# A change to a kernel

A Trainium2 kernel in raw Bass. Each change is traced through the code before it is run; then its result is given, and at the end why.

## The inputs

From the reference program:

~~~python
kernel_name = 'mk_xattn_ffn_d1_seqx_r4_99e47b'
~~~

The reference program's inputs, by name, type and shape:

~~~text
x: float32 [8, 512, 256]
ctx_512: float32 [8, 1024, 128]
L0_xattn_Wk: float32 [256, 256]
L0_xattn_bk: float32 [256]
L0_xattn_Wq: float32 [256, 256]
L0_xattn_bq: float32 [256]
L0_xattn_Wv: float32 [256, 256]
L0_xattn_bv: float32 [256]
L0_xattn_Wck: float32 [128, 256]
L0_xattn_bck: float32 [256]
L0_xattn_Wcq: float32 [256, 256]
L0_xattn_bcq: float32 [256]
L0_xattn_Wcv: float32 [128, 256]
L0_xattn_bcv: float32 [256]
L0_xattn_Wp: float32 [256, 256]
L0_xattn_bp: float32 [256]
L0_ffn_gate_w: float32 [8, 256]
L0_ffn_ln_gamma: float32 [256]
L0_ffn_ln_beta: float32 [256]
L0_ffn_fc1s: float32 [8, 1024, 256]
L0_ffn_b1s: float32 [8, 1024]
L0_ffn_fc2s: float32 [8, 256, 1024]
L0_ffn_b2s: float32 [8, 256]
~~~

## The kernel

This version passes the check below. Parts that the changes do not touch are left out, as marked.

~~~python
import itertools
from collections import namedtuple
from contextlib import ExitStack
import concourse.bass as bass
from concourse import mybir
F32 = mybir.dt.float32
F32R = mybir.dt.float32r
BF16 = mybir.dt.bfloat16
I32 = mybir.dt.int32
U32 = mybir.dt.uint32
ALU = mybir.AluOpType
ACT = mybir.ActivationFunctionType
AX = mybir.AxisListType
P = 128
H, D = 16, 16
UH = 4
UNITS = H // UH
# ... lines 18 to 20 left out
SHIFT_ROWS = 2
SIDES = 2
SIDE = P // SIDES
MAX_ROWS = SIDE - SHIFT_ROWS
# ... lines 25 to 28 left out
CROSS_IT = 8
ITS = 12
A_PER_IT = 4
N_A = ITS * A_PER_IT
N_EXP = UH * ITS
SCORE_BANKS = 3
RING = 4
BANKS = SCORE_BANKS + RING
HALF_PIECES = ("q", "qc", "k", "kc0", "kc1")
V_PIECES = ("v", "vc0", "vc1")
OUT_PIECES = ("out_cross", "out_self")
PROJ_PIECES = ("proj0", "proj1")
LATER = ("yT0", "yT1", *PROJ_PIECES, "zT0", "zT1", "gate")
# ... lines 42 to 59 stand in the diff
        return not (last and g == UNITS - 1)
    if name in OUT_PIECES:
        return not (first and g == 0)
    if name in LATER or (name in V_PIECES and half == 1):
        return not first
    return not last
def pieces(first, last):
    return [(g, i, name, half) for (g, i), names in sorted(PLAN.items()) for name, half in names
            if exists(name, half, g, first, last)]
def pieces_at(first, last, g, i):
    return [piece for piece in pieces(first, last) if piece[:2] == (g, i)]
PROLOGUE = (("y0T0", 0), ("y0T1", 0), *((n, 0) for n in HALF_PIECES),
            *((n, 0) for n in V_PIECES),
            *((n, 1) for n in V_PIECES), *((n, 1) for n in HALF_PIECES), ("shift", 0))
ALONE = PROLOGUE.index(("qc", 1))
UNWEIGHTED = 2
PIECE_EVERY = 5
def piece_beside(a):
    n = ALONE + a // PIECE_EVERY
    return n if a >= 0 and a % PIECE_EVERY == 0 and n < len(PROLOGUE) - 1 else None
EPILOGUE = (("out_cross", 0), ("out_self", 0), ("yT0", 0), ("yT1", 0), ("proj0", 0), ("proj1", 0), ("zT0", 0),
            ("zT1", 0), ("gate", 0))
def is_copied(name):
    return not (name in COL or name == "shift" or name in OUT_PIECES or name in PROJ_PIECES)
Piece = namedtuple("Piece", "name half of unit number copies")
def copies(names):
# ... lines 86 to 92 stand in the diff
        n = n + count([p[2] for p in pieces(True, False)]) + (b - 1) * count([p[2] for p in pieces(False, False)])
    return n
def batch_piece(b, first, last, g, i, name, half):
# ... lines 96 to 104 stand in the diff
def find_piece(b, first, last, name, half=0):
# ... lines 106 to 112 stand in the diff
def score_turns():
    order = []
    for g in range(UNITS):
        for i in range(ITS):
# ... lines 117 to 119 left out
    return order + [None] * (-len(order) % SCORE_BANKS)
def ring_turns():
    order = []
    for g in range(UNITS):
        for i in range(ITS):
            order += [("max", g, i, 0), ("max", g, i, 1)]
            order += [("piece", *p) for p in pieces_at(False, False, g, i) if by_vector(p[2])]
            order += [("max", g, i, 2), ("max", g, i, 3)]
# ... lines 128 to 138 stand in the diff
def user_before(turns, banks, turn, first, last):
    k = turns.index(turn) - banks
    while k >= 0 and not used(turns[k], first, last):
        k -= banks
    if k >= 0:
        return turns[k], True
    k += len(turns)
    while turns[k] is None:
# ... lines 147 to 164 stand in the diff
def head_place(h):
    return SIDE * (h % SIDES), h // SIDES
def attention(nc, x, ctx_in, w, z_rows, out, parts_dram, shift_dram, s_all):
    B, T, C = x.shape
    CC, TC = ctx_in.shape[1:]
    KT = C // P
    NT = T // P
    NC_T = TC // P
    E = w["fc1s"].shape[0]
    assert T == 512 and C == 2 * P and CC == P and NC_T == CROSS_IT and NT + CROSS_IT == ITS
    with ExitStack() as stack:
# ... lines 176 to 181 left out
        q_stack = sb("q_stack", [P, UNITS, UH // SIDES, Q_COLS], F32R)
        k_stack = sb("k_stack", [P, UNITS, UH // SIDES, K_COLS], F32R)
        probs = sb("probs", [P, 4, 2, T])
        parts = sb("parts", [P, 2, Q_COLS + K_COLS], F32R)
        x_sb = sb("x_sb", [P, NT, C])
        y0T = sb("y0T", [P, KT, T])
# ... lines 188 to 197 left out
        u_sb = sb("u_sb", [P, 2, T])
        y_sb = sb("y_sb", [P, NT, C])
        y_add = sb("y_add", [P, NT, UH, D])
# ... lines 201 to 210 left out
        ident = sb("ident", [P, P])
# ... lines 212 to 215 left out
        row_max = sb("row_max", [P, 2, UH, 2, NT])
        pool_idle = sb("pool_idle", [P, 17])
        dve_idle = sb("dve_idle", [P, 1])
        shift = sb("shift", [2 * UH * NT, 2, P], F32R)
        bank_ps = ps("bank_ps", [P, BANKS, T])
# ... lines 221 to 232 left out
        slot_in = [sem(f"slot_in{s}") for s in range(UNITS)]
        shift_high = sem("shift_high"); shift_low = sem("shift_low")
        maxin_ready = sem("maxin_ready")
        max_done = sem("max_done"); diagonal_seen = sem("diagonal_seen")
        rowmax_done = sem("rowmax_done")
        shift_out = sem("shift_out")
        shift_in = [sem(f"shift_in{s}") for s in range(UNITS)]
        scores_ready = sem("scores_ready")
        exp_done = sem("exp_done")
# ... lines 242 to 245 left out
        y_part = sem("y_part"); y_done = sem("y_done")
# ... lines 247 to 267 left out
        def bank_of(turn):
            if turn[0] == "max" or turn[0] == "piece" and by_vector(turn[3]):
                return bank_ps[:, SCORE_BANKS + RING_TURNS.index(turn) % RING]
            return bank_ps[:, SCORE_TURNS.index(turn) % SCORE_BANKS]
        def prologue_bank(n):
            return bank_ps[:, n % BANKS if n < ALONE else n % SCORE_BANKS]
        def epilogue_bank(n):
            return bank_ps[:, n % SCORE_BANKS]
        FILL = 16 * 2 * len(Q_PART) * SIDES
# ... lines 277 to 281 left out
        def _(sp):
# ... lines 283 to 300 left out
            def store_parts(piece, stacked=None):
                name, hf = piece.name, piece.half
                a, e = COL[name]
                sp.wait_ge(*freed(piece))
                if stacked is not None and name == HALF_PIECES[0]:
                    for slot in (2 * hf, 2 * hf + 1):
# ... lines 307 to 313 stand in the diff
                    .rearrange("(h s d) n -> s d h n", s=SIDES, d=D)
                for r in range(len(Q_PART)):
                    for side in range(SIDES):
                        rows = slice(SIDE * side + D * r, SIDE * side + D * r + D)
                        sp.dma_start(q_stack[rows, slot].bitcast(F32), heads(Q_PART[r], 0, Q_COLS)[side])\
                            .then_inc(slot_in[slot], 16)
                        sp.dma_start(k_stack[rows, slot].bitcast(F32), heads(K_PART[r], Q_COLS, Q_COLS + K_COLS)[side])\
                            .then_inc(slot_in[slot], 16)
            def put_shift(slot, number):
                sp.wait_ge(shift_low, number + 1)
                sp.dma_start(shift_dram[slot % 2].rearrange("t (r q) -> r t q", q=P), shift[:].bitcast(F32))\
                    .then_inc(shift_out, 16)
                sp.wait_ge(shift_out, 16 * number + 16)
                rows = shift_dram[slot % 2].rearrange("t (h s n) -> s t h n", s=SIDES, n=Q_COLS)
                for side in range(SIDES):
                    sp.dma_start(q_stack[SIDE * side + MAX_ROWS:SIDE * side + SIDE, slot].bitcast(F32), rows[side])\
                        .then_inc(shift_in[slot], 16)
# ... lines 331 to 338 left out
            def load_residual(n):
                sp.dma_start(x1[:], tokens(x, n)).then_inc(xr_in, 16)
            def batch(b, first, last, more):
# ... lines 342 to 377 stand in the diff
                    load_residual(b)
            load_tokens(0)
            load_context(0)
            load_weights()
            sp.wait_ge(*freed(prologue_piece(PROLOGUE.index(("y0T1", 0)))))
# ... lines 383 to 385 left out
            for side in range(SIDES):
                rows = k_stack[SIDE * side + MAX_ROWS:SIDE * side + SIDE].rearrange("p s h n -> p (s h n)").bitcast(F32)
                sp.dma_start(rows.rearrange("p (c n) -> p c n", n=T),
                             ones_row[0:SHIFT_ROWS].unsqueeze(1).broadcast_to(
                                 [SHIFT_ROWS, UNITS * UH // SIDES * K_COLS // T, T])).then_inc(ones_in, 16)
            for hf in range(2):
                for name in HALF_PIECES:
                    store_parts(prologue_piece(PROLOGUE.index((name, hf))))
                fill(2 * hf, hf + 1)
                fill(2 * hf + 1, hf + 1)
            put_shift(0, 0)
# ... lines 397 to 403 left out
        def score_span(i):
            if i < CROSS_IT:
                return 0, T, T + i * P
            return (i - CROSS_IT) * P, 0, (i - CROSS_IT) * P
        @block.tensor
        def _(pe):
            def score_pair(b, g, i, p, first, last):
                u = UNITS * b + g
                if i == 0 and p == 0:
                    pe.wait_ge(shift_in[g], 32 * b + 32)
                q0, qc, kc = score_span(i)
                for side in (1, 0):
                    turn = ("score", g, i, p, side)
                    bank_free(b, first, last, turn)
                    base, pair = head_place(2 * p + side)
                    pe.matmul(bank_of(turn)[:, q0:T], k_stack[base:base + SIDE, g, pair, kc:kc + P],
                              q_stack[base:base + SIDE, g, pair, qc + q0:qc + T], start=True, stop=True)\
                        .then_inc(scores_ready, 1)
            def values(b, g, i):
                u = UNITS * b + g
                if i < CROSS_IT:
# ... lines 425 to 431 stand in the diff
                for h in range(UH):
                    mm = pe.matmul(out_ps[32 * h:32 * h + 32, q0:T], v[:, g // 2, kt, g % 2 * UH + h, :],
                                   probs[:, i % 2 * 2 + h // 2, h % 2, q0:T],
                                   start=kt == 0, stop=i in (CROSS_IT - 1, ITS - 1))
                mm.then_inc(pv_done, 1)
            def max_input(b, g, a, bank):
                kind, h, qt, chunk = MAX_ORDER[a]
                if a == 0:
                    pe.wait_ge(slot_in[g], FILL * b + FILL)
                if kind == "cross":
                    qc, k0, n = T + qt * P, T + chunk * T, T
# ... lines 443 to 451 stand in the diff
                return mm
            def product(dst, pairs):
                for n, (lhs, rhs) in enumerate(pairs):
                    mm = pe.matmul(dst, lhs, rhs, start=n == 0, stop=n == len(pairs) - 1)
                return mm
            def piece(piece, bank):
                name, hf, b, unit = piece.name, piece.half, piece.of, piece.unit
                c = int(name[-1]) if name[-1].isdigit() else 0
                cols = slice(hf * P, hf * P + P)
# ... lines 461 to 467 stand in the diff
                    mm = transpose4(bank, [u_sb[:, s, t * P:(t + 1) * P] for t in range(NT)])
                elif name in ("yT0", "yT1"):
                    pe.wait_ge(y_done, UNITS * b + UNITS)
                    mm = transpose4(bank, [y_sb[:, t, c * P:(c + 1) * P] for t in range(NT)])
                elif name in ("proj0", "proj1"):
                    for t in (0, 1):
                        tok = slice((2 * c + t) * P, (2 * c + t + 1) * P)
                        mm = product(bank[:, t * C:(t + 1) * C], [(yT[:, k, tok], w_p[:, k, :]) for k in range(KT)])
                elif name in ("zT0", "zT1"):
                    pe.wait_ge(ln_done[1], b + 1)
                    mm = transpose4(bank, [z_sb[:, t, c * P:(c + 1) * P] for t in range(NT)])
                elif name == "gate":
                    for t in range(NT):
                        mm = product(bank[:, t * E:(t + 1) * E],
                                     [(zT[:, k, t * P:(t + 1) * P], gateT[:, k, :]) for k in range(KT)])
                elif name in ("y0T0", "y0T1"):
                    pe.wait_ge(ln_done[0], b + 1)
                    mm = transpose4(bank, [x_sb[:, t, c * P:(c + 1) * P] for t in range(NT)])
                elif name in ("q", "qc", "k"):
                    wt = {"q": w_q, "qc": w_cq, "k": w_k}[name]
                    mm = product(bank[:], [(wt[:, k, cols], y0T[:, k, :]) for k in range(KT)])
                elif name in ("kc0", "kc1"):
                    pe.wait_ge(c_in, 16 * b + 16)
                    mm = product(bank[:], [(w_ck[:, cols], ctxT[:, c * T:(c + 1) * T])])
                elif name == "v":
                    for t in range(NT):
                        mm = product(bank[:, t * P:(t + 1) * P],
                                     [(y0T[:, k, t * P:(t + 1) * P], w_v[:, k, cols]) for k in range(KT)])
                elif name in ("vc0", "vc1"):
                    for t in range(NT):
                        tok = slice((NT * c + t) * P, (NT * c + t + 1) * P)
                        mm = product(bank[:, t * P:(t + 1) * P], [(ctxT[:, tok], w_cv[:, cols])])
                mm.then_inc(piece_full, 1)
            def bank_free(b, first, last, turn):
                ring = turn[0] == "max" or turn[0] == "piece" and by_vector(turn[3])
                turns, banks = (RING_TURNS, RING) if ring else (SCORE_TURNS, SCORE_BANKS)
                user, same = user_before(turns, banks, turn, first, last)
                if not same and first and not ring:
# ... lines 506 to 527 stand in the diff
                        maxima(1)
                        for at in pieces_at(first, last, g, i):
                            bank_free(b, first, last, ("piece", *at))
                            if at[2:] == ("q", 0):
                                pe.wait_ge(*freed(find_piece(b, first, last, "y0T1")))
                            elif at[2] == "proj0":
                                pe.wait_ge(*freed(find_piece(b, first, last, "yT1")))
                            elif at[2] == "gate":
                                pe.wait_ge(*freed(find_piece(b, first, last, "zT1")))
                            piece(batch_piece(b, first, last, *at), bank_of(("piece", *at)))
                        maxima(2)
                        score_pair(b, g, i, 1, first, last)
# ... lines 540 to 551 stand in the diff
                        piece(prologue_piece(n), prologue_bank(n))
            def prologue_freed():
                pe.wait_ge(*freed(prologue_piece(PROLOGUE.index(("vc1", 1)))))
                pe.wait_ge(*freed(prologue_piece(max(n for n in range(len(PROLOGUE) - 1) if n < ALONE
                                                     and PROLOGUE[n][0] in COL))))
            pe.wait_ge(consts, 1)
            for n in range(ALONE):
                if n == UNWEIGHTED:
                    pe.wait_ge(weights_in, LOADS)
                    pe.wait_ge(*freed(prologue_piece(n - 1)))
                if n >= BANKS:
# ... lines 563 to 573 stand in the diff
            for b in range(1, B - 1):
                batch(b, False, False)
            batch(B - 1, False, True)
            values(B - 1, UNITS - 1, ITS - 1)
            pe.wait_ge(exp_done, N_EXP * UNITS * B)
            for n, (name, _) in enumerate(EPILOGUE):
                if n >= SCORE_BANKS:
                    pe.wait_ge(*freed(epilogue_piece(B - 1, n - SCORE_BANKS)))
                if name == "proj0":
                    pe.wait_ge(*freed(epilogue_piece(B - 1, EPILOGUE.index(("yT1", 0)))))
                elif name == "gate":
                    pe.wait_ge(*freed(epilogue_piece(B - 1, EPILOGUE.index(("zT1", 0)))))
                piece(epilogue_piece(B - 1, n), epilogue_bank(n))
        @block.scalar
        def _(act):
# ... lines 589 to 595 stand in the diff
                    nc.scalar.activation(probs[:, i % 2 * 2 + p, side, q0:T],
                                         bank_of(("score", g, i, p, side))[:, q0:T], ACT.Exp, scale=SCALE)\
                        .then_inc(exp_done, 1)
# ... lines 599 to 605 stand in the diff
                nc.scalar.copy(u_sb[:, s, :], out_ps[:]).then_inc(u_ready, 1)
            def piece(piece, bank):
                name, hf, unit = piece.name, piece.half, piece.unit
                c = int(name[-1]) if name[-1].isdigit() else 0
                if by_vector(name):
                    return
                act.wait_ge(piece_full, piece.number + 1)
                if name == "shift":
                    act.wait_ge(shift_out, 16 * unit)
                    nc.scalar.mul(shift[:, 0, :], bank[0:2 * UH * NT, 0:P], -1.0).then_inc(shift_high, 1)
                elif name in ("yT0", "yT1"):
                    nc.scalar.activation(yT[:, c, :], bank[:], ACT.Identity, bias=bias_v[:, 2, c:c + 1])\
                        .then_inc(copied, 1)
                elif name in ("zT0", "zT1", "y0T0", "y0T1"):
                    dst = (y0T if name[0] == "y" else zT)[:, c, :]
                    nc.scalar.copy(dst, bank[:]).then_inc(copied, 1)
                elif name == "gate":
                    nc.scalar.activation(th[:].rearrange("p t e -> p (t e)"), bank[:, 0:NT * E], ACT.Tanh)\
                        .then_inc(copied, 1)
# ... lines 625 to 631 stand in the diff
                else:
                    v = (v_self if name == "v" else v_cross)[:, hf, NT * c:NT * c + NT, :, 0:D]
                    nc.scalar.copy(v, bank[:].rearrange("p (t h d) -> p t h d", t=NT, d=D)).then_inc(copied, 1)
            def batch(b, first, last):
                for g in range(UNITS):
                    for i in range(ITS):
                        exp_pair(b, g, i, 0)
                        for at in pieces_at(first, last, g, i):
                            piece(batch_piece(b, first, last, *at), bank_of(("piece", *at)))
# ... lines 641 to 643 left out
                        elif i == 0 and not first:
                            copy_out(b - 1, UNITS - 1, 1)
                        elif i == CROSS_IT:
                            copy_out(b, g, 0)
            for n in range(len(PROLOGUE)):
# ... lines 649 to 651 left out
                piece(prologue_piece(n), prologue_bank(n))
# ... lines 653 to 656 left out
            copy_out(B - 1, UNITS - 1, 1)
            for n in range(len(EPILOGUE)):
                piece(epilogue_piece(B - 1, n), epilogue_bank(n))
        @block.vector
        def _(dve):
# ... lines 662 to 668 stand in the diff
                       else row_max[:, g % 2, h, 0, qt:qt + 1])
                dve.wait_ge(maxin_ready, N_A * u + a + 1)
                if kind == "cross":
                    nc.vector.tensor_reduce(dst, bank[:, 0:n], AX.X, ALU.max).then_inc(max_done, 1)
                else:
                    dve.sem_inc(diagonal_seen, 1)
                    nc.vector.tensor_tensor_reduce(masked[:, a % 2, 0:n], bank[:, 0:n], causal[:, T - n:T], 1.0, LOWEST,
                                                   ALU.add, ALU.max, dst).then_inc(max_done, 1)
            def finish_maxima(b, g):
                u = UNITS * b + g
                dve.wait_ge(max_done, N_A * u + N_A)
                nc.vector.tensor_reduce(row_max[:, g % 2, :, 1, :], chunk_max[:].rearrange("p (h t) c -> p h t c", h=UH),
                                        AX.X, ALU.max).then_inc(rowmax_done, 1)
# ... lines 682 to 690 left out
            def added(piece, bank):
                name, b, unit = piece.name, piece.of, piece.unit
# ... lines 693 to 703 stand in the diff
                    dve.wait_ge(rden_done, 2 * unit + s + 1)
                    nc.vector.tensor_tensor(y, sums[:, :, :, 0:D], rden[:, s].unsqueeze(3).broadcast_to([P, NT, UH, D]),
                                            ALU.mult).then_inc(y_part, 1)
                else:
                    c = PROJ_PIECES.index(name)
                    dve.wait_ge(xb_done, b + 1)
                    rows = x1[:, 2 * c:2 * c + 2, :].rearrange("p t c -> p (t c)")
                    nc.vector.tensor_tensor(rows, bank[:], rows, ALU.add).then_inc(proj_added, 1)
# ... lines 712 to 714 left out
            def low_half(piece, bank):
                name, hf = piece.name, piece.half
                a, e = COL[name]
                dve.wait_ge(high_done, number_of(piece) + 1)
                nc.vector.scalar_tensor_tensor(
                    out=parts[:, 1, a:e], in0=bank[:], scalar=bias[:, BIAS[name], hf:hf + 1],
                    in1=parts[:, 0, a:e], op0=ALU.add, op1=ALU.subtract).then_inc(low_done, 1)
            def low_shift(piece, bank):
                dve.wait_ge(shift_high, piece.unit + 1)
                nc.vector.scalar_tensor_tensor(
                    out=shift[:, 1, :], in0=bank[0:2 * UH * NT, 0:P], scalar=-1.0, in1=shift[:, 0, :],
# ... lines 726 to 733 left out
            def piece(piece, bank):
                if by_vector(piece.name):
                    added(piece, bank)
                elif piece.name in COL:
                    low_half(piece, bank)
                elif piece.name == "shift":
                    low_shift(piece, bank)
                elif piece.name == "gate":
# ... lines 742 to 764 stand in the diff
            nc.vector.memset(ones_row[:], 1.0).then_inc(ones_set, 1)
            dve.wait_ge(weights_in, LOADS)
            nc.vector.tensor_tensor(bias_v[:, 2, :], bias_v[:, 0, :], bias_v[:, 1, :], ALU.add).then_inc(v_bias_done, 1)
# ... lines 768 to 783 stand in the diff
            batch(MORE, False, False, False)
            batch(B - 1, False, True, False)
            for n in range(len(EPILOGUE)):
                piece(epilogue_piece(B - 1, n), epilogue_bank(n))
        @block.gpsimd
        def _(pool):
# ... lines 790 to 812 left out
            def second_norm(n):
                normalize(1, lambda t: z_sb[:, t, 0:C], lambda t: x1[:, t, :], n + 1)
# ... lines 815 to 821 stand in the diff
            def mask(b, g, i):
                q0 = score_span(i)[0]
                for p in range(2):
                    pool.wait_ge(exp_done, N_EXP * (UNITS * b + g) + UH * i + 2 * p + 2)
                    hold()
                    tile = probs[:, i % 2 * 2 + p, :, q0:q0 + P]
                    nc.gpsimd.affine_select(out=tile, in_=tile, pattern=[[0, 2], [1, P]], compare_op=ALU.is_ge,
                                            fill=0.0, base=0, channel_multiplier=-1).then_inc(mask_done, 1)
            def batch(b, first, last, more):
                for g in range(UNITS):
                    for i in range(ITS):
                        if i >= CROSS_IT:
                            mask(b, g, i)
                        for at in pieces_at(first, last, g, i):
                            if at[2] == "out_self":
                                add_heads(batch_piece(b, first, last, *at))
                        if (g, i) == (3, 4) and more:
                            normalize(0, lambda t: x_sb[:, t, :], lambda t: x_sb[:, t, :], b + 3)
                        if (g, i) == (0, 1) and first:
# ... lines 841 to 847 stand in the diff
            nc.gpsimd.memset(minus_half[:], -0.5)
            nc.gpsimd.memset(pool_idle[:], 0.0).then_inc(pool_set, 1)
            pool.wait_ge(pool_set, 1)
            nc.gpsimd.affine_select(out=ident[:], in_=ident[:], compare_op=ALU.not_equal, fill=1.0, base=0,
                                    pattern=[[-1, P]], channel_multiplier=1).then_inc(consts, 1)
            nc.gpsimd.affine_select(out=causal[:, T - P:T], in_=causal[:, T - P:T], compare_op=ALU.is_ge, fill=NEG,
                                    base=0, pattern=[[-1, P]], channel_multiplier=1).then_inc(consts, 1)
# ... lines 855 to 857 left out
            nc.gpsimd.memset(k_stack[:].bitcast(F32), 0.0).then_inc(stacks_clear, 1)
# ... lines 859 to 863 left out
            add_heads(epilogue_piece(B - 1, EPILOGUE.index(("out_self", 0))))
            residual(B - 1)
            second_norm(B - 1)
def feed_forward(nc, w, z_rows, out, s_all):
    E, C, F = w["fc1s"].shape
# ... lines 869 to 878 left out
    with ExitStack() as stack:
# ... lines 880 to 898 left out
        ident = sb("ff_ident", [P, P])
# ... lines 900 to 931 left out
        rstd_step = sem("ff_rstd_step"); y_done = sem("ff_y_done")
# ... lines 933 to 938 left out
        def _(sp):
# ... lines 940 to 964 left out
        def _(pe):
            def item_y(e, k):
# ... lines 967 to 969 left out
                pe.wait_ge(y_done, e + 1)
# ... lines 971 to 1027 left out
        def _(act):
# ... lines 1029 to 1038 left out
        def _(dve):
# ... lines 1040 to 1096 left out
            def normalize(e):
# ... lines 1098 to 1101 left out
                nz.then_inc(y_done, 1)
# ... lines 1103 to 1210 left out
        def _(pool):
# ... lines 1212 to 1266 left out
def list_tiles(f, tiles=32):
# ... lines 1268 to 1294 left out
def program(nc, x, ctx_in, w, out, z_rows=None):
    B, T, C = x.shape
# ... lines 1297 to 1304 left out
~~~

## The check

Each version is built for the chip and then run in the instruction-level simulator with its race detector on. The run must end, and the outputs must be finite and agree with the reference within bounds. A version can fail by a data race, a semaphore race, a deadlock, NaN or inf, wrong values, a read of memory that it has not written, or a refusal by the build. The simulator fills memory that was never written with NaN and refuses most reads of bytes that still belong to an earlier tile.

## Change 1, to the kernel above

~~~diff
--- before.py
+++ after.py
@@ -42,18 +42,18 @@
 COL = {"q": (0, 512), "qc": (512, 1024), "k": (1024, 1536), "kc0": (1536, 2048), "kc1": (2048, 2560)}
 BIAS = {"q": 0, "qc": 1, "k": 2, "kc0": 3, "kc1": 3}
 Q_COLS, K_COLS = 1024, 1536
+LEAD = N_A + 20
 PLAN = {
-    (0, 0): (("shift", 0),), (0, 1): (("v", 1),), (0, 3): (("vc0", 1),), (0, 4): (("out_cross", 0),),
-    (0, 5): (("out_self", 0),), (0, 7): (("vc1", 1),), (0, 8): (("y0T0", 0),), (0, 9): (("y0T1", 0),),
-    (0, 10): (("q", 0),), (0, 11): (("qc", 0),),
-    (1, 0): (("shift", 0),), (1, 1): (("k", 0),), (1, 2): (("kc0", 0),), (1, 4): (("kc1", 0),),
-    (1, 5): (("yT0", 0),), (1, 6): (("yT1", 0),), (1, 8): (("out_cross", 0),), (1, 9): (("out_self", 0),),
-    (1, 11): (("q", 1),),
-    (2, 0): (("shift", 0),), (2, 1): (("qc", 1),), (2, 3): (("k", 1),), (2, 5): (("out_cross", 0),),
-    (2, 6): (("out_self", 0),), (2, 8): (("kc0", 1),), (2, 9): (("proj0", 0),), (2, 11): (("proj1", 0),),
-    (3, 0): (("shift", 0),), (3, 1): (("kc1", 1),), (3, 2): (("v", 0),), (3, 4): (("vc0", 0),),
-    (3, 5): (("out_cross", 0),), (3, 6): (("out_self", 0),), (3, 7): (("vc1", 0),), (3, 8): (("zT0", 0),),
-    (3, 9): (("zT1", 0),), (3, 10): (("gate", 0),),
+    (0, 1): (("v", 1),), (0, 2): (("out_cross", 0),), (0, 3): (("out_self", 0),), (0, 4): (("vc0", 1),),
+    (0, 5): (("vc1", 1),), (0, 6): (("yT0", 0),), (0, 7): (("yT1", 0),), (0, 8): (("shift", 0),),
+    (0, 9): (("y0T0", 0), ("y0T1", 0)), (0, 11): (("q", 0),),
+    (1, 0): (("qc", 0),), (1, 2): (("k", 0),), (1, 4): (("out_cross", 0),), (1, 5): (("out_self", 0),),
+    (1, 6): (("kc0", 0),), (1, 7): (("kc1", 0),), (1, 8): (("shift", 0),), (1, 10): (("proj0", 0),),
+    (2, 0): (("proj1", 0),), (2, 2): (("q", 1),), (2, 4): (("out_cross", 0),), (2, 5): (("out_self", 0),),
+    (2, 6): (("vc0", 0),), (2, 8): (("shift", 0),), (2, 9): (("qc", 1),), (2, 11): (("k", 1),),
+    (3, 0): (("kc0", 1),), (3, 1): (("kc1", 1),), (3, 2): (("v", 0),), (3, 4): (("out_cross", 0),),
+    (3, 5): (("out_self", 0),), (3, 6): (("vc1", 0),), (3, 7): (("zT0", 0),), (3, 8): (("shift", 0), ("zT1", 0)),
+    (3, 10): (("gate", 0),),
 }
 def exists(name, half, g, first, last):
     if name == "shift":
@@ -86,7 +86,7 @@
     return sum(is_copied(name) for name in names)
 def prologue_piece(n):
     name, half = PROLOGUE[n]
-    return Piece(name, half, 0, Unit(0, 0), n, copies([name for name, _ in PROLOGUE[:n + 1]]))
+    return Piece(name, half, 0, 0, n, copies([name for name, _ in PROLOGUE[:n + 1]]))
 def earlier(b, first, count):
     n = count([name for name, _ in PROLOGUE])
     if not first:
@@ -96,9 +96,9 @@
     done = pieces(first, last)
     names = [p[2] for p in done[:done.index((g, i, name, half)) + 1]]
     if name == "shift":
-        unit = Unit(b, g + 1) if g < UNITS - 1 else Unit(b + 1, 0)
+        unit = UNITS * b + g + 1
     else:
-        unit = Unit(b, g - 1) if g else Unit(b - 1, UNITS - 1)
+        unit = UNITS * b + g - 1
     of = b - 1 if name in LATER else b if name in V_PIECES and half == 1 else b + 1
     return Piece(name, half, of, unit, earlier(b, first, len) + len(names) - 1,
                  earlier(b, first, copies) + copies(names))
@@ -106,7 +106,7 @@
     return batch_piece(b, first, last, *next(p for p in pieces(first, last) if p[2:] == (name, half)))
 def epilogue_piece(b, n):
     names = [*(p[2] for p in pieces(False, True)), *(name for name, _ in EPILOGUE[:n + 1])]
-    return Piece(*EPILOGUE[n], b, Unit(b, UNITS - 1), earlier(b, False, len) + len(names) - 1,
+    return Piece(*EPILOGUE[n], b, UNITS * b + UNITS - 1, earlier(b, False, len) + len(names) - 1,
                  earlier(b, False, copies) + copies(names))
 def by_vector(name):
     return name in OUT_PIECES or name in PROJ_PIECES
@@ -128,11 +128,14 @@
     return order + [None] * (-len(order) % RING)
 SCORE_TURNS, RING_TURNS = score_turns(), ring_turns()
 RING_LEAD = -sum(turn is None for turn in RING_TURNS) % RING
+def max_place(b, g, i, n):
+    s = N_A * (UNITS * b + g) + A_PER_IT * i + n + LEAD
+    return s // N_A, s % N_A
 def used(turn, first, last):
     if turn is None:
         return False
     if turn[0] == "max":
-        return not (last and turn[1] >= 2)
+        return not (last and max_place(0, *turn[1:])[0] >= UNITS)
     if turn[0] == "piece":
         return exists(turn[3], turn[4], turn[1], first, last)
     return True
@@ -147,18 +150,6 @@
         k -= banks
     assert turns[k][0] != "piece"
     return turns[k], False
-class Unit:
-    def __init__(self, b, g):
-        self.b, self.g = b, g
-    def __radd__(self, n):
-        return n + UNITS * self.b + self.g
-    __add__ = __radd__
-    def __rmul__(self, n):
-        return n * UNITS * self.b + n * self.g
-def unit_parity(unit):
-    return unit.g % 2
-def unit_group(unit):
-    return unit.g
 MAX_ORDER = [(kind, SIDES * pair + side, t, chunk)
              for pair in range(UH // SIDES) for t in range(4)
              for kind, chunk in (("cross", 0), ("cross", 1), ("self", 0)) for side in range(SIDES)]
@@ -307,7 +298,9 @@
                         sp.wait_ge(slot_in[slot], stacked)
                 sp.dma_start(parts_dram[hf, :, :, a:e].rearrange("t c n -> c t n"), parts[:, :, a:e].bitcast(F32))\
                     .then_inc(parts_out, 16)
-            def fill(slot, halves):
+            def fill(slot, halves, scores=None):
+                if scores is not None:
+                    sp.wait_ge(scores_ready, scores)
                 hf, at = slot // 2, slot % 2 * UH * D
                 sp.wait_ge(parts_out, PARTS * halves)
                 heads = lambda part, a, e: parts_dram[hf, part, at:at + UH * D, a:e]\
@@ -342,36 +335,30 @@
                 def project(names, hf):
                     for name in names:
                         store_parts(find_piece(b, first, last, name, hf), FILL * b + FILL)
-                put_shift(1, 4 * b + 1)
                 if first:
                     load_residual(b)
                 else:
-                    sp.wait_ge(scores_ready, N_EXP * (4 * b))
-                    fill(3, 2 * b + 2)
+                    fill(3, 2 * b + 2, N_EXP * (4 * b))
                 if not last:
                     sp.wait_ge(*freed(find_piece(b, first, last, "vc1", 1) if not first
                                       else prologue_piece(PROLOGUE.index(("kc1", 1)))))
                     load_context(b + 1)
+                put_shift(1, 4 * b + 1)
                 if more:
                     sp.wait_ge(*freed(find_piece(b, first, last, "y0T1")))
                     load_tokens(b + 2)
                 if not last:
-                    project(("q", "qc"), 0)
+                    project(("q", "qc", "k", "kc0", "kc1"), 0)
                 put_shift(2, 4 * b + 2)
                 if not last:
-                    project(("k", "kc0", "kc1"), 0)
-                    sp.wait_ge(scores_ready, N_EXP * (4 * b + 1))
-                    fill(0, 2 * b + 3)
+                    fill(0, 2 * b + 3, N_EXP * (4 * b + 1))
+                    fill(1, 2 * b + 3, N_EXP * (4 * b + 2))
                     project(("q",), 1)
                 put_shift(3, 4 * b + 3)
                 if not last:
-                    sp.wait_ge(scores_ready, N_EXP * (4 * b + 2))
-                    fill(1, 2 * b + 3)
-                    project(("qc", "k", "kc0"), 1)
+                    project(("qc", "k", "kc0", "kc1"), 1)
+                    fill(2, 2 * b + 4, N_EXP * (4 * b + 3))
                     put_shift(0, 4 * b + 4)
-                    project(("kc1",), 1)
-                    sp.wait_ge(scores_ready, N_EXP * (4 * b + 3))
-                    fill(2, 2 * b + 4)
                 if not first:
                     store_results(b - 1, b)
                     stored(b)
@@ -425,7 +412,7 @@
                     pe.wait_ge(exp_done, N_EXP * u + UH * i + UH)
                 else:
                     pe.wait_ge(mask_done, 2 * NT * u + 2 * (i - CROSS_IT) + 2)
-                if i in (0, CROSS_IT) and not (isinstance(b, int) and u == 0 and i == 0):
+                if i in (0, CROSS_IT) and (u > 0 or i > 0):
                     pe.wait_ge(u_ready, 2 * u + (i > 0))
                 q0 = score_span(i)[0]
                 v, kt = (v_cross, i) if i < CROSS_IT else (v_self, i - CROSS_IT)
@@ -443,9 +430,8 @@
                 else:
                     qc, k0, n = qt * P, 0, (qt + 1) * P
                 base, pair = head_place(h)
-                pe.matmul(bank[:, 0:n], q_stack[base:base + MAX_ROWS, g, pair, qc:qc + P],
-                          k_stack[base:base + MAX_ROWS, g, pair, k0:k0 + n], start=True, stop=True)\
-                    .then_inc(maxin_ready, 1)
+                return pe.matmul(bank[:, 0:n], q_stack[base:base + MAX_ROWS, g, pair, qc:qc + P],
+                                 k_stack[base:base + MAX_ROWS, g, pair, k0:k0 + n], start=True, stop=True)
             def transpose4(bank, sources):
                 for n, src in enumerate(sources):
                     mm = pe.transpose(bank[:, n * P:(n + 1) * P], src, ident[:])
@@ -461,7 +447,7 @@
                 if name == "shift":
                     pe.wait_ge(rowmax_done, unit + 1)
                     mm = pe.transpose(bank[0:2 * UH * NT, 0:P],
-                                      row_max[:, unit_parity(unit)].rearrange("p h s t -> p (h s t)"), ident[:])
+                                      row_max[:, unit % 2].rearrange("p h s t -> p (h s t)"), ident[:])
                 elif name in ("out_cross", "out_self"):
                     s = int(name == "out_self")
                     pe.wait_ge(u_ready, 2 * unit + s + 1)
@@ -506,22 +492,24 @@
                     return
                 back = 0 if same else UNITS
                 if user[0] == "max":
-                    _, g, i, n = user
-                    pe.wait_ge(max_done, N_A * (UNITS * b + g + 2 - back) + A_PER_IT * i + n + 1)
+                    u, a = max_place(b, *user[1:])
+                    pe.wait_ge(max_done, N_A * (u - back) + a + 1)
                 elif user[0] == "score":
                     _, g, i, p, side = user
-                    pe.wait_ge(exp_done, N_EXP * (UNITS * b) + N_EXP * (g - back) + UH * i + 2 * p + 2 - side)
+                    pe.wait_ge(exp_done, N_EXP * (UNITS * b + g - back) + UH * i + 2 * p + 2 - side)
                 else:
                     pe.wait_ge(*freed(batch_piece(b, first, last, *user[1:])))
             def batch(b, first, last):
                 for g in range(UNITS):
                     for i in range(ITS):
-                        ahead = not (last and g >= 2)
-                        to = (b, g + 2) if g < 2 else (b + 1, g - 2)
                         def maxima(n):
-                            if ahead:
-                                bank_free(b, first, last, ("max", g, i, n))
-                                max_input(*to, A_PER_IT * i + n, bank_of(("max", g, i, n)))
+                            turn = ("max", g, i, n)
+                            bank_free(b, first, last, turn)
+                            if used(turn, first, last):
+                                u, a = max_place(b, g, i, n)
+                                max_input(u // UNITS, u % UNITS, a, bank_of(turn)).then_inc(maxin_ready, 1)
+                            else:
+                                max_input(b, g, A_PER_IT * i + n, bank_of(turn))
                         before = (b, g, i - 1) if i else (b, g - 1, ITS - 1) if g else (b - 1, UNITS - 1, ITS - 1)
                         maxima(0)
                         score_pair(b, g, i, 0, first, last)
@@ -540,12 +528,13 @@
                         maxima(3)
                         if not (first and g == 0 and i == 0):
                             values(*before)
-            def prologue_maxima(g, beside):
-                for a in range(N_A):
-                    if N_A * g + a >= RING:
-                        pe.wait_ge(max_done, N_A * g + a - RING + 1)
-                    max_input(0, g, a, bank_ps[:, SCORE_BANKS + (a + RING_LEAD) % RING])
-                    n = piece_beside(a) if beside else None
+            def prologue_maxima(start, stop):
+                for s in range(start, stop):
+                    if s >= RING:
+                        pe.wait_ge(max_done, s - RING + 1)
+                    max_input(0, s // N_A, s % N_A, bank_ps[:, SCORE_BANKS + (s + RING_LEAD) % RING])\
+                        .then_inc(maxin_ready, 1)
+                    n = piece_beside(s)
                     if n is not None:
                         if n >= ALONE + SCORE_BANKS:
                             pe.wait_ge(*freed(prologue_piece(n - SCORE_BANKS)))
@@ -563,11 +552,11 @@
                     pe.wait_ge(*freed(prologue_piece(n - BANKS)))
                 piece(prologue_piece(n), prologue_bank(n))
             prologue_freed()
-            prologue_maxima(0, True)
+            prologue_maxima(0, N_A)
             n = len(PROLOGUE) - 1
             pe.wait_ge(*freed(prologue_piece(n - 1)))
             piece(prologue_piece(n), prologue_bank(n))
-            prologue_maxima(1, False)
+            prologue_maxima(N_A, LEAD)
             pe.wait_ge(*freed(prologue_piece(n)))
             pe.wait_ge(ones_in, 16 * SIDES)
             batch(0, True, False)
@@ -589,7 +578,7 @@
             def exp_pair(b, g, i, p):
                 u = UNITS * b + g
                 q0 = score_span(i)[0]
-                if not (isinstance(b, int) and u == 0 and i < 2):
+                if u > 0 or i >= 2:
                     act.wait_ge(pv_done, ITS * u + i - 1)
                 for side in (1, 0):
                     act.wait_ge(scores_ready, N_EXP * u + UH * i + 2 * p + 2 - side)
@@ -599,7 +588,7 @@
             def copy_out(b, g, s):
                 u = UNITS * b + g
                 act.wait_ge(pv_done, ITS * u + (ITS if s else CROSS_IT))
-                if s == 0 and not (isinstance(b, int) and u == 0):
+                if s == 0 and u > 0:
                     act.wait_ge(y_part, 2 * u - 1)
                 elif s == 1:
                     act.wait_ge(y_part, 2 * u)
@@ -625,7 +614,7 @@
                 elif name in COL:
                     a, e = COL[name]
                     halves = 2 * piece.of + hf
-                    if not (isinstance(halves, int) and halves == 0):
+                    if halves > 0:
                         act.wait_ge(parts_out, PARTS * halves)
                     nc.scalar.activation(parts[:, 0, a:e], bank[:], ACT.Identity,
                                          bias=bias[:, BIAS[name], hf:hf + 1]).then_inc(high_done, 1)
@@ -662,7 +651,7 @@
             def maximum(b, g, a, bank):
                 u = UNITS * b + g
                 kind, h, qt, chunk = MAX_ORDER[a]
-                if a == 0 and not (isinstance(u, int) and u == 0):
+                if a == 0 and u > 0:
                     dve.wait_ge(rowmax_done, u)
                 n = T if kind == "cross" else (qt + 1) * P
                 dst = (chunk_max[:, h * NT + qt, chunk:chunk + 1] if kind == "cross"
@@ -693,11 +682,11 @@
                 dve.wait_ge(piece_full, piece.number + 1)
                 if name in OUT_PIECES:
                     s = OUT_PIECES.index(name)
-                    g = unit_group(unit)
+                    g = unit % UNITS
                     sums = bank[:].rearrange("p (t h d) -> p t h d", t=NT, h=UH)
                     nc.vector.reciprocal(rden[:, s], sums[:, :, :, D]).then_inc(rden_done, 1)
                     if s:
-                        dve.wait_ge(y_done, unit + 0)
+                        dve.wait_ge(y_done, unit)
                         y = y_add[:]
                     else:
                         y = y_sb[:, :, g * UH * D:(g + 1) * UH * D].rearrange("p t (h d) -> p t h d", h=UH)
@@ -742,23 +731,23 @@
                     expert_weights(piece)
             def batch(b, first, last, more):
                 for g in range(UNITS):
-                    ahead = not (last and g >= 2)
-                    to = (b, g + 2) if g < 2 else (b + 1, g - 2)
                     for i in range(ITS):
                         for n in range(A_PER_IT):
+                            turn = ("max", g, i, n)
                             if n == 2:
                                 for at in pieces_at(first, last, g, i):
                                     piece(batch_piece(b, first, last, *at), bank_of(("piece", *at)))
-                            if ahead:
-                                maximum(*to, A_PER_IT * i + n, bank_of(("max", g, i, n)))
+                            if used(turn, first, last):
+                                u, a = max_place(b, g, i, n)
+                                maximum(u // UNITS, u % UNITS, a, bank_of(turn))
+                                if a == N_A - 1:
+                                    finish_maxima(u // UNITS, u % UNITS)
                         if (g, i) == (3, 2) and more:
                             dve.wait_ge(x_in, 16 * b + 48)
                             norm_stats(0, lambda t: x_sb[:, t, :], b + 3)
                         if (g, i) == (0, 0) and first:
                             dve.wait_ge(x_in, 32)
                             norm_stats(0, lambda t: x_sb[:, t, :], 2)
-                    if ahead:
-                        finish_maxima(*to)
             nc.vector.memset(q_stack[:].bitcast(F32), 0.0).then_inc(stacks_clear, 1)
             dve.wait_ge(x_in, 16)
             norm_stats(0, lambda t: x_sb[:, t, :], 1)
@@ -768,16 +757,14 @@
             dve.wait_ge(consts, 2)
             for n in range(ALONE):
                 piece(prologue_piece(n), prologue_bank(n))
-            for a in range(N_A):
-                maximum(0, 0, a, bank_ps[:, SCORE_BANKS + (a + RING_LEAD) % RING])
-                n = piece_beside(a)
+            for s in range(LEAD):
+                maximum(0, s // N_A, s % N_A, bank_ps[:, SCORE_BANKS + (s + RING_LEAD) % RING])
+                n = piece_beside(s)
                 if n is not None:
                     piece(prologue_piece(n), prologue_bank(n))
-            finish_maxima(0, 0)
-            piece(prologue_piece(len(PROLOGUE) - 1), prologue_bank(len(PROLOGUE) - 1))
-            for a in range(N_A):
-                maximum(0, 1, a, bank_ps[:, SCORE_BANKS + (a + RING_LEAD) % RING])
-            finish_maxima(0, 1)
+                if s == N_A - 1:
+                    finish_maxima(0, 0)
+                    piece(prologue_piece(len(PROLOGUE) - 1), prologue_bank(len(PROLOGUE) - 1))
             batch(0, True, False, True)
             for b in range(1, MORE):
                 batch(b, False, False, True)
@@ -815,7 +802,7 @@
                 pool.wait_ge(ln_done[1], n + 1)
                 nc.gpsimd.tensor_tensor(x1[:], x1[:], z_sb[:, :, 0:C], ALU.add).then_inc(base_done, 1)
             def add_heads(piece):
-                g = unit_group(piece.unit)
+                g = piece.unit % UNITS
                 y = y_sb[:, :, g * UH * D:(g + 1) * UH * D]
                 pool.wait_ge(*freed(piece))
                 nc.gpsimd.tensor_tensor(y, y, y_add[:].rearrange("p t h d -> p t (h d)"), ALU.add).then_inc(y_done, 1)
@@ -841,7 +828,7 @@
                             normalize(0, lambda t: x_sb[:, t, :], lambda t: x_sb[:, t, :], 2)
                         if (g, i) == (0, 6) and not first:
                             residual(b - 1)
-                        if (g, i) == (2, ITS - 1) and not first:
+                        if (g, i) == (2, 3) and not first:
                             second_norm(b - 1)
             nc.gpsimd.memset(ident[:], 0.0)
             nc.gpsimd.memset(causal[:], 0.0)
~~~

### Trace

1. The diff, in order.
 - `LEAD = N_A + 20` is new, and `PLAN` moves most pieces; shift goes from (g,0) to (g,8).
 - `Unit` objects become plain integers in `prologue_piece`, `batch_piece` and `epilogue_piece`, and their helpers go.
 - `max_place` is added; `used` now depends on it.
 - SP: `fill` takes its `scores_ready` wait, and `batch` is reordered.
 - PE: `max_input` returns its matmul uncounted; `bank_free`, `maxima` and `prologue_maxima` use the new place; unused turns issue matmuls without an increment.
 - ACT: only the integer guards change.
 - DVE: maxima, `finish_maxima` and prologue follow the flat index.
 - Pool: `second_norm` moves from (2,11) to (2,3).

2. `PLAN`: are turn lists still consistent? Ring turns are 192 max + 8 out + 2 proj = 202, padded to 204, so `RING_LEAD` is 2. Score turns hold 192 scores + 27 pieces = 219, a multiple of 3. Both lists end in (3,11) max or score turns, so `assert turns[k][0] != "piece"` holds.

3. Integer units. Shift gives `UNITS * b + g + 1`; at g=3 that is 4b+4, the old `Unit(b + 1, 0)`. Output at g=0 gives 4b-1, whose `unit % UNITS` is 3. Same values. The guards `u > 0` agree for integers.

4. `max_place`. The prologue covers s=0..67. Batch 0's first turn is s=68: unit 1, a=20. At (0,6,3) s=95: unit 1 is finished. At (0,7,0) s=96: unit 2, a=0. In the last batch (2,6,3) is s=191, unit 3 finished; from (2,7,0) s≥192 and turns are unused. PE and DVE use the same `used` and the same place, so `maxin_ready` and `max_done` advance in one order. At a==47 DVE calls `finish_maxima`, which waits `N_A * u + N_A`, just produced.

5. The ring joint with the prologue. Turn 0 wraps to k=200, ("max",3,11,2): s=144+46+68=258, u=5, a=18, so the wait is 48*(5-4)+19=67. The prologue's s=66 used bank (66+2)%4=0, and count 67 covers it. Turn 1 gets 68 for s=67, bank 1. Turn 2 meets None at 202 and goes to 198: s=64, bank 2, wait 65. Exact.

6. Does `piece_beside(s)` now fire for s≥48? `ALONE` is 14 and `len(PROLOGUE) - 1` is 18; n=14+s//5<18 leaves s=0,5,10,15. No extra piece. DVE drains prologue shift right after s=47 and PE issues it after s=47; both agree.

7. Unused turns: can an uncounted matmul overwrite a bank still being read? `bank_free(b, first, last, turn)` runs before the test. `user_before` skips unused turns and returns the last used one, so at (2,7,0) it waits for a real maximum, and after `out_cross` at (3,4) it waits for that piece's `freed`. Earlier uncounted matmuls are on PE itself, and the Trainium skill's TensorE page says matmuls complete in program order. The operands are slot g of the last batch, filled and unreplaced since no fill follows when last, and rows up to `MAX_ROWS` exclude the shift rows. The epilogue uses score banks only. Closed.

8. Row maxima. Shift at (g,8) waits `rowmax_done` for unit g+1, finished at (g,6). Meanwhile unit g+2, whose maxima start at (g,7), writes the other parity of `row_max`. Unit g+3 starts at (g+1,7), its matmul behind the transpose on PE and its DVE write behind `maxin_ready`. `chunk_max` reuse is held by `dve.wait_ge(rowmax_done, u)` at a==0.

9. SP order, b=0: residual, context after prologue kc1, `put_shift(1,1)` from (0,8), tokens after y0T1 at (0,9), half 0 stores q (0,11) through kc1 (1,7), `put_shift(2)` from (1,8), fill 0, fill 1 after all scores of group 1, q half 1 (2,2), `put_shift(3)` (2,8), remaining half 1 by (3,1), fill 2 after group 2, `put_shift(0,4)` (3,8). Every wait names an event earlier in PE's order than the next consumer: slot 0 is wanted at (2,7), slot 1 at (3,7), slot 2 at next (0,7), slot 3 at next (1,7), its fill being first in that batch. A middle batch adds vc1 half 1 at (0,5), still before (0,8). No cycle.

10. Do fills overwrite live stack rows? Fill 1 waits `N_EXP * (4b+2)`, all scores of slot 1; its maxima are earlier on PE. Fill 2 waits 4b+3, fill 3 next batch waits all four. `parts_dram` half 0 is rewritten only after `slot_in` 0 and 1 reach `FILL * b + FILL`. `parts` is rewritten after `parts_out` reaches `PARTS * halves`: q half 1 at (2,2) asks 2b+3 halves, and kc1 of half 0 was stored before `put_shift(2)`.

11. `shift_dram[slot % 2]` reuse: `put_shift(2)` waits a `shift_low` from a transpose at (1,8), which PE issues after waiting `shift_in[0]` at (0,0). `shift` itself is guarded by `shift_out` at 16*unit.

12. Activations. y0T is rewritten at (0,9), after its last reader, v half 1 at (0,1). Context is reloaded after vc1 (0,5), the last reader. v_self half 1 is rewritten at (0,1), after `values(3,11)` issued at (0,0). vc0 half 0 at (2,6) follows group 1's cross values, ended near (1,8); v half 0 at (3,2) follows (1,11). `freed` counts of projections keep their order q, qc, k, kc0, kc1.

13. Output chain. The unit-3 outputs at (0,2),(0,3) follow the ACT copy at i=0; the cross copy at (g,8) needs `y_part` 2u-1, given by (g,4). `y_done` reaches 4b after (0,3); yT waits it at (0,6). y_sb slot 0 is rewritten at (1,4), after yT. proj0 (1,10) waits `xb_done` from residual at (0,6). proj1 at (2,0) precedes `second_norm` at (2,3), and zT0 at (3,7) waits `ln_done[1]`. The lines of `normalize` and the statistics after proj1 are left out; nothing printed contradicts them.

14. Pool stalling at (2,3) holds later work, among it `add_heads` at (2,5) and the masks from (2,8) on; DVE's proj1 at (2,0) does not need those. No cycle there.

15. No fault is established. The riskiest new access is the uncounted matmul into a ring bank, closed by `bank_free(b, first, last, turn)` ahead of it; next is the SP reorder, where every wait precedes its consumer. The remaining doubt lies in unseen lines. The forecast is a pass.

Verdict before the run: it passes the check (chance of passing: 83 in 100).

### Result

The version failed with a data race.

~~~text
PsumBankConflict: PSUM bank conflict (core 0): PE WRITE(bank_ps) and the earlier PE WRITE(bank_ps) both use PSUM bank 6, partitions 0-31, and nothing orders them: the earlier instruction is PE instruction #5500 and engine PE is only synchronized with PE instructions through #5498. PSUM collision: two Tensor Engine matmuls from different row tiles (stationary operands at SBUF partitions 64 and 0, tiling mode 64x128) write the same PSUM bank quadrant (partitions 0-127 and 0-127) without ordering. The PE array runs different row tiles of one tiling mode concurrently; on trn2 this is NRT error 1004 (PSUM_COLLISION) at 4 or more fp32 columns per matmul and silently wrong sums at 1-2 columns.
Prior Instruction I-10485 :  PE Matmult wait:S[max_done]>=1536 out=[dt.float32@bank_ps_set+3072:[[3584, 128], [1, 512]]] in=[dt.float32r@k_stack_set+796672:[[12288, 62], [1, 512]], dt.float32r@q_stack_set+531200:[[8192, 62], [1, 128]]] start_tensor_calc=True stop_tensor_calc=True tile_size=(64, 128) tile_position=(64, 0) 
Current Instruction I-10506 :  PE Matmult wait:S[max_done]>=1536 out=[dt.float32@bank_ps_set+3072:[[3584, 128], [1, 512]]] in=[dt.float32r@k_stack_set+9728:[[12288, 62], [1, 512]], dt.float32r@q_stack_set+7040:[[8192, 62], [1, 128]]] start_tensor_calc=True stop_tensor_calc=True tile_size=(64, 128) tile_position=(0, 0) 
~~~

## Trying a fix

Step 7 covers the uncounted matmuls against readers, but program order does not order two row tiles writing one bank. Both matmuls in the message come from `max_input(b, g, A_PER_IT * i + n, bank_of(turn))` in the last batch. The current one (row tile 0) has q offset 7040 = 3*2048 + 512 + 384, so it is (3,4,2), a=18, ring index 160+2+8+1 = 171, bank 3+3 = 6. The prior one (row tile 64) is (3,3,3), a=15, index 167, also bank 6. Both wait only for `max_done` 1536, the maximum of (2,6,3). `out_cross` at (3,4) takes a ring turn and flips the side against the bank; (3,5,0) after (3,4,1) has the same slip. A repair can order such writes or keep each bank's unused turns on one row tile. Taking the side from the ring index does the latter at every unused turn and adds no semaphore.

~~~diff
--- before.py
+++ after.py
@@ -510,5 +510,6 @@
                                 max_input(u // UNITS, u % UNITS, a, bank_of(turn)).then_inc(maxin_ready, 1)
                             else:
-                                max_input(b, g, A_PER_IT * i + n, bank_of(turn))
+                                side = RING_TURNS.index(turn) % SIDES
+                                max_input(b, g, A_PER_IT * i + n // SIDES * SIDES + side, bank_of(turn))
                         before = (b, g, i - 1) if i else (b, g - 1, ITS - 1) if g else (b - 1, UNITS - 1, ITS - 1)
                         maxima(0)
~~~

RING is 4, so equal banks mean equal index parity, and every uncounted matmul in a bank now starts at one stack side. The first still waits for a real maximum, and those after a piece wait for its `freed`. The index into `MAX_ORDER` stays in 0 to 47 and the slot stays filled; no count changes. The output pieces write after uncounted matmuls that the score waits already cover. A second fault in left-out lines or later in the run remains possible. Chance of passing: 86 in 100.

The patched version passed the check.

The pass confirms the cure: each bank's unused turns now stay on one row tile, so queue order suffices. No wait is added and no spare matmul dropped; only (3,4,2), (3,4,3), (3,5,0) and (3,5,1) take the neighbouring `MAX_ORDER` entry, so nothing of the change is given up. Before the patch the turns at ring indices 171 to 173 and 176 to 178 each had the other side from the turn four before, in the same bank; the try names two of these six pairs, and the patch covers them all. No other printed place needs mending. The patched version was not run on a chip.

## Why change 1 failed

The deciding rule is on the Trainium skill's PSUM page: different row tiles must not write one bank at the same time, and software must order them. Before the change, `if ahead` left the unused turns out, and in counted turns `max_done` puts the Vector engine's read between two writes of a bank.

That page records an error on trn2 for the overlap, but several PE instructions separate this pair; whether they overlap on a chip is not run.

The trace in hindsight. Step 7 went wrong. It asked about the right access and closed it with the TensorE page's program order, without checking the operands' start partitions. The Trainium skill's PSUM page, which itself says PSUM writes land in issue order, makes the exception for different row tiles.

`head_place` gives partition 0 or 64 by head, and `MAX_ORDER` alternates sides. Ring indices set beside sides would have shown the mismatch.

The same step also says that after `out_cross` the wait is on that piece's `freed`. That holds only for the later turns in its own bank, from index 174 on. The turns at 171 to 173 use the other three banks and still wait for a real maximum.

Step 15 repeats the false closure: `bank_free` ahead of the matmul does not order it after the earlier uncounted one. The patched version still adds no such order; it makes it unnecessary, since two writes from one row tile need only queue order.

To carry over. When a change adds PE matmuls whose PSUM results nobody reads or waits for, list the row tile of each successive write to one bank. Two writes from different row tiles of one tiling mode into one bank and quadrant need, between them, a wait that shows the first complete (a wait on a later PE matmul's completion can do so) or an explicit drain, and a piece inserted in the bank rotation can break a pairing that held before.
